# A change to a kernel

A Trainium2 kernel in Tile. Each change is traced through the code before it is run; then its result is given, and at the end why.

## The inputs

From the reference program:

~~~python
kernel_name = 'mk_adj_preln_d4_adj_512_17d222'
~~~

The reference program's inputs, by name, type and shape:

~~~text
x: float32 [128, 64, 512]
adj: float32 [128, 64, 64]
nodemask: float32 [128, 64]
L0_gnn_Wqk: float32 [512, 1024]
L0_gnn_Wv: float32 [512, 512]
L1_gnn_Wq_w: float32 [512, 512]
L1_gnn_Wq_b: float32 [512]
L1_gnn_Wk_w: float32 [512, 512]
L1_gnn_Wk_b: float32 [512]
L1_gnn_Wv_w: float32 [512, 512]
L1_gnn_Wv_b: float32 [512]
L2_gnn_Wq: float32 [512, 512]
L2_gnn_bq: float32 [512]
L2_gnn_Wk: float32 [512, 512]
L2_gnn_bk: float32 [512]
L2_gnn_Wv: float32 [512, 512]
L2_gnn_bv: float32 [512]
L2_gnn_Wo: float32 [512, 512]
L2_gnn_bo: float32 [512]
L3_gnn_Wv: float32 [512, 512]
L3_gnn_bv: float32 [512]
L3_gnn_aw: float32 [1024, 1]
L3_gnn_ab: float32 [1]
L3_gnn_Wk: float32 [3, 512, 512]
L3_gnn_bk: float32 [3, 512]
~~~

## The kernel

This version passes the check below. Lines that stand in the diff are not repeated here, as marked.

~~~python
from contextlib import ExitStack
import concourse.bass as bass
import concourse.tile as tile
from concourse import mybir
from concourse.masks import make_identity
from concourse._compat import with_exitstack
FP = mybir.dt.float32
FR = mybir.dt.float32r
AF = mybir.ActivationFunctionType
ALU = mybir.AluOpType
AX = mybir.AxisListType
P = 128
N = 64
D = 512
K = D // P
# ... lines 16 to 21 stand in the diff
        self.hi, self.lo = hi, lo
    def __getitem__(self, i):
        return Split(self.hi[i], self.lo[i])
@with_exitstack
def kernel_body(ctx: ExitStack, tc: tile.TileContext, a: dict, out: bass.AP):
    nc = tc.nc
    x_d, adj_d, adjT_d, mask_d = a["x"], a["adj"], a["adjT"], a["nodemask"]
    n_tok = x_d.shape[0]
    n_blk = n_tok // T
    const = ctx.enter_context(tc.tile_pool(name="const", bufs=1))
    wpool = ctx.enter_context(tc.tile_pool(name="weights", bufs=1))
    big = ctx.enter_context(tc.tile_pool(name="big", bufs=2))
    med = ctx.enter_context(tc.tile_pool(name="med", bufs=2))
    small = ctx.enter_context(tc.tile_pool(name="small", bufs=2))
    dram = ctx.enter_context(tc.tile_pool(name="dram", bufs=1, space=bass.MemoryType.DRAM))
    ps_tr = ctx.enter_context(tc.tile_pool(name="ps_tr", bufs=2, space=bass.MemoryType.PSUM))
    ps_mm = ctx.enter_context(tc.tile_pool(name="ps_mm", bufs=4, space=bass.MemoryType.PSUM))
    ps_sc = ctx.enter_context(tc.tile_pool(name="ps_sc", bufs=2, space=bass.MemoryType.PSUM))
    def psum(name: str, shape=None):
        return ps_mm.tile(shape or [P, D], FP, tag="mm", name=name)
    def matmul3(ps, u, v, start: bool, stop: bool):
        nc.tensor.matmul(ps, u.hi, v.hi, start=start, stop=False)
        nc.tensor.matmul(ps, u.hi, v.lo, start=False, stop=False)
        nc.tensor.matmul(ps, u.lo, v.hi, start=False, stop=stop)
    def split_into(s, src):
        nc.scalar.copy(s.hi, src)
        nc.vector.tensor_tensor(s.lo, src, s.hi.bitcast(FP), ALU.subtract)
    def split_tile(pool, shape, tag: str, name: str, **kw):
        return Split(
            pool.tile(shape, FR, tag=f"{tag}h", name=f"{name}h", **kw),
# ... lines 52 to 86 stand in the diff
    def weight(slot: int, name: str):
        w = weight_slot(slot, name)
        for k in range(K):
            split_into(w[:, k, :], raw(name, k))
        return w
    def column(name: str):
        c = const.tile([P, K], FP, tag=name, name=name)
        nc.scalar.dma_start(c, a[name])
        return c
    def row(slot: int, name: str, src=None):
        r = const.tile([P, D], FP, tag=f"row{slot}", name=f"row_{name}")
        nc.scalar.dma_start(r, (a[name] if src is None else src).to_broadcast([P, D]))
        return r
    def product_weight(slot: int, u: str, v: str, name: str):
        w = weight_slot(slot, name)
        pm = [psum(f"pw_{name}_{m}") for m in range(K)]
        for k in range(K):
            uk, vk = raw(u, k), raw(v, k)
            for m in range(K):
                nc.tensor.matmul(
                    pm[m], uk[:, m * P : (m + 1) * P], vk, start=(k == 0), stop=(k == K - 1)
                )
        for m in range(K):
            split_into(w[:, m, :], pm[m])
        return w
    def spread(c, name: str):
        s = med.tile([P, K, P], FP, tag="h", name=f"spread_{name}")
        nc.vector.tensor_copy(s, c.unsqueeze(2).to_broadcast([P, K, P]))
        return s
    def rows_of(cs, w: str, name: str):
        ss = [spread(c, f"{name}{i}") for i, c in enumerate(cs)]
        ps = [psum(f"row_{name}{i}") for i in range(len(cs))]
        for k in range(K):
            wk = raw(w, k)
            for s, p in zip(ss, ps):
                nc.tensor.matmul(p, s[:, k, :], wk, start=(k == 0), stop=(k == K - 1))
        return ps
    ident = const.tile([P, P], FP, tag="ident", name="ident")
    make_identity(nc, ident)
    ones_bd = const.tile([P, P], FP, tag="ones_bd", name="ones_bd")
    nc.gpsimd.memset(ones_bd, 0.0)
# ... lines 128 to 134 stand in the diff
        s = split_tile(const, [P, TT, P], f"bd{i}", f"bd{i}")
        nc.gpsimd.memset(s.hi.bitcast(FP), 0.0)
# ... lines 137 to 143 stand in the diff
    turn = {"bd": 0, "pbd": 0}
# ... lines 145 to 157 stand in the diff
            m = mask_d[2 * TT * b : 2 * TT * (b + 1), :].rearrange("(t g) j -> g t j", g=2)
            for g in range(2):
                nc.sync.dma_start(
# ... lines 161 to 213 stand in the diff
            matmul3(pm, hT[:, k, t * P : (t + 1) * P], w[:, k, :], k == 0, stop and k == K - 1)
        return pm
    def products(uT, vT, name: str):
        ps = ps_sc.tile([P, TT, N], FP, tag="sc", name=f"sc_{name}")
        for t in range(TT):
            for k in range(K):
# ... lines 220 to 226 stand in the diff
    def normalised_bd(e, eps: float, name: str):
        den = ps_sc.tile([P, TT * N], FP, tag="sc", name=f"den_{name}")
        nc.tensor.matmul(den, ones_bd, e.rearrange("p t i -> p (t i)"), start=True, stop=True)
        r = small.tile([P, TT, N], FP, tag="r", name=f"r_{name}", bufs=2)
        rf = r.rearrange("p t i -> p (t i)")
        if eps:
            nc.vector.tensor_scalar(rf, den, eps, None, ALU.add)
            nc.vector.reciprocal(rf, rf)
        else:
            nc.vector.reciprocal(rf, den)
        nc.vector.tensor_tensor(r, e, r, ALU.mult)
        bd = next_of("bd", bds)
        for g in range(2):
# ... lines 240 to 250 stand in the diff
        nc.vector.tensor_reduce(wt, sa, AX.X, ALU.add)
        nc.vector.tensor_tensor(wt, wt, mcol[:, b * TT : (b + 1) * TT], ALU.mult)
        wT = ps_sc.tile([TT, 2, N], FP, tag="sc", name=f"wT_{b}")
        nc.tensor.transpose(wT.rearrange("t g i -> t (g i)"), wt, ident)
        mx = small.tile([TT, 2], FP, tag="mx0", name=f"mx0_{b}")
        nc.vector.tensor_reduce(mx, wT, AX.X, ALU.max)
        ex = small.tile([TT, 2, N], FP, tag="ex", name=f"ex_{b}")
        nc.vector.tensor_tensor(ex, wT, mx.unsqueeze(2).to_broadcast([TT, 2, N]), ALU.subtract)
        nc.scalar.activation(ex, ex, AF.Exp)
        tot = small.tile([TT, 2], FP, tag="tot", name=f"tot_{b}")
        nc.vector.tensor_reduce(tot, ex, AX.X, ALU.add)
        nc.vector.reciprocal(tot, tot)
        nc.vector.tensor_tensor(ex, ex, tot.unsqueeze(2).to_broadcast([TT, 2, N]), ALU.mult)
        pa = ps_sc.tile([P, TT], FP, tag="sc", name=f"pa_{b}")
# ... lines 265 to 285 stand in the diff
        vs = {}
        def values(t: int):
            v = vs[t] = split_tile(med, [P, D], "v", f"v1_{b}_{t}", bufs=4)
            split_into(v, project(hT, w["v"], t, f"v1_{b}"))
        def output(t: int):
# ... lines 291 to 364 stand in the diff
                for g in range(2):
                    h = slice(g * N, (g + 1) * N)
                    copy = nc.scalar.copy if par else nc.vector.tensor_copy
                    copy(pb[h, :, par, h], pt[par * N : (par + 1) * N, :, h])
        cT = {}
        def context(t: int):
            pc = psum(f"pc_{b}_{t}", [P, HP, P])
            for c in range(HP):
                for par in range(2):
                    f = (2 * c + par) * N
                    nc.tensor.matmul(
                        pc[par * N : (par + 1) * N, c, :],
                        vs[t][:, f : f + N], pbs[t][:, c, par, :],
                        start=True, stop=True,
                    )
            cT[t] = split_tile(med, [P, K, P], "v", f"cT_{b}_{t}", bufs=4)
            split_into(cT[t], pc)
        def output(t: int):
            po = psum(f"o2_{b}_{t}")
# ... lines 384 to 413 stand in the diff
            pm = project(hT, w[i], t, f"y{i}_{b}", stop=(i == 2))
            if i < 2:
                matmul3(pm, bd[:, t, :], y[t], False, True)
            if i:
                y[t] = split_tile(med, [P, D], "v", f"y{i}_{b}_{t}", bufs=4)
                split_into(y[t], pm)
            else:
# ... lines 421 to 434 stand in the diff
            nc.vector.tensor_tensor(
                z[h], pi[h, :, h], sj[h].unsqueeze(2).to_broadcast([N, TT, N]), ALU.add
            )
        e = small.tile([P, TT, N], FP, tag="e", name=f"e3_{b}")
# ... lines 439 to 468 stand in the diff
            for k in range(K):
                nc.tensor.matmul(
# ... lines 471 to 490 stand in the diff
    def weights2_add():
        r = row(2, "L2_bo")
        nc.vector.tensor_tensor(r, rows_of([column("L2_bv")], "L2_Wo", "bo")[0], r, ALU.add)
        add_rows[2] = r
    w3 = {}
    def weights3_rows():
        aw = const.tile([P, 2, K], FP, tag="aw", name="aw")
        nc.scalar.dma_start(aw, a["L3_aw"])
        bv = column("L3_bv")
        ab = const.tile([P, 1], FP, tag="ab", name="ab")
        nc.scalar.dma_start(ab, a["L3_ab"].to_broadcast([P, 1]))
        dot_rows[3] = []
        for i, pu in enumerate(rows_of([aw[:, 0, :], aw[:, 1, :]], "L3_WvT", "u")):
            u = const.tile([P, D], FP, tag=f"row{i}", name=f"u{i}")
            nc.vector.tensor_copy(u, pu)
            dot_rows[3].append(u)
        s = spread(bv, "bv3")
        pc = ps_sc.tile([P, 2], FP, tag="sc", name="pc3")
        for k in range(K):
            nc.tensor.matmul(pc, s[:, k, :], aw[:, :, k], start=(k == 0), stop=(k == K - 1))
        cc = const.tile([P, 2], FP, tag="cc", name="cc")
        nc.vector.tensor_copy(cc, pc)
        c = w3["c"] = const.tile([P, 1], FP, tag="c3", name="c3")
        nc.vector.tensor_tensor(c, cc[:, 0:1], cc[:, 1:2], ALU.add)
        nc.vector.tensor_tensor(c, c, ab, ALU.add)
        for i in range(1, 3):
            bi = med.tile([P, D], FP, tag="h", name=f"bk{i}")
            nc.scalar.dma_start(bi, a["L3_bk"][i : i + 1, :].to_broadcast([P, D]))
            nc.gpsimd.tensor_tensor(bs, bs, bi, ALU.add)
# ... lines 520 to 563 stand in the diff
    x = i["x"]
    g, n, d = x.shape
    return {
        "x": x.reshape(g * n, d),
        "adj": i["adj"].reshape(g * n, n),
        "adjT": i["adj"].transpose(0, 2, 1).reshape(g * n, n),
        "nodemask": i["nodemask"],
        "maskcol": i["nodemask"].reshape(g * n // P, P).T,
        "L0_WqT": i["L0_gnn_Wqk"][:, :D].T,
        "L0_WkT": i["L0_gnn_Wqk"][:, D:].T,
        "L0_Wv": i["L0_gnn_Wv"],
        "L1_Wq": i["L1_gnn_Wq_w"],
        "L1_Wk": i["L1_gnn_Wk_w"],
        "L1_Wv": i["L1_gnn_Wv_w"].T,
        "L1_bq": column(i["L1_gnn_Wq_b"]),
        "L1_bk": column(i["L1_gnn_Wk_b"]),
        "L1_bv": i["L1_gnn_Wv_b"].reshape(1, D),
        "L2_Wq": i["L2_gnn_Wq"].T,
        "L2_Wk": i["L2_gnn_Wk"].T,
        "L2_Wv": i["L2_gnn_Wv"].T,
        "L2_Wo": i["L2_gnn_Wo"].T,
        "L2_bq": column(i["L2_gnn_bq"]),
        "L2_bk": column(i["L2_gnn_bk"]),
        "L2_bv": column(i["L2_gnn_bv"]),
        "L2_bo": i["L2_gnn_bo"].reshape(1, D),
        "L3_WvT": i["L3_gnn_Wv"].T,
        "L3_bv": column(i["L3_gnn_bv"]),
        "L3_aw": i["L3_gnn_aw"].reshape(2, K, P).transpose(2, 0, 1),
        "L3_ab": i["L3_gnn_ab"].reshape(1, 1),
        "L3_Wk0": i["L3_gnn_Wk"][0],
        "L3_Wk1": i["L3_gnn_Wk"][1],
        "L3_Wk2": i["L3_gnn_Wk"][2],
        "L3_bk": i["L3_gnn_bk"],
    }
def kernel(**inputs):
    import numpy as _np
    import concourse.bacc as _bacc
    import concourse.tile as _tile
    from concourse import mybir as _mybir
    from concourse.bass_utils import run_bass_kernel_spmd as _run
    nc = _bacc.Bacc("TRN2", target_bir_lowering=False, num_devices=1)
    arrays, args = {}, {}
    for name, v in _laid_out({k: _np.asarray(v) for k, v in inputs.items()}).items():
        v = _np.ascontiguousarray(v)
        arrays[f"in_{name}_dram"] = v
        args[name] = nc.dram_tensor(
            f"in_{name}_dram", v.shape, _mybir.dt.from_np(v.dtype), kind="ExternalInput"
        ).ap()
    shape = inputs["x"].shape
    out = nc.dram_tensor("out_0_dram", (shape[0] * shape[1], shape[2]), FP, kind="ExternalOutput").ap()
    with _tile.TileContext(nc) as tc:
        kernel_body(tc, args, out)
    r = _run(nc, [arrays], core_ids=[0])
    return r.results[0]["out_0_dram"].reshape(shape)
~~~

## The check

Each version is built for the chip and then run in the instruction-level simulator with its race detector on. The run must end, and the outputs must be finite and agree with the reference within bounds. A version can fail by a data race, a semaphore race, a deadlock, NaN or inf, wrong values, a read of memory that it has not written, or a refusal by the build. The simulator fills memory that was never written with NaN and refuses most reads of bytes that still belong to an earlier tile. Tile gives a tile its slot at its first write; tiles of one tag take their slots in the order in which the code first writes them, while other ready work may be reordered; a deadlock over slots is found when the kernel is built. The race detector takes semaphore waits and drains, with what follows from them, as order. Queue order serves between TensorE's matmuls and transposes, except in the row-tile case below; on another engine it does not order a compute instruction's write after an earlier compute instruction's read, whatever the distance. It also counts as data races, when nothing orders them, two engines on one PSUM bank and 32-partition quadrant, reads included; two matmuls from different row tiles of one tiling mode into one bank and quadrant; and two Pool instructions in which different Q7 cores both read or both write the same 16 partitions, the cores being counted from each operand's start partition. A wait on an engine's compute instruction covers its earlier compute instructions. Most reads of SBUF or PSUM bytes last written under another tensor's name are refused, padding included.

## Change 1, to the kernel above

~~~diff
--- before.py
+++ after.py
@@ -16,6 +16,8 @@
 HP = 4
 TT = 4
 T = TT * P
+Q, B32 = 4, 32
+X_BUFS = 10
 EPS = 1e-5
 class Split:
     def __init__(self, hi, lo):
@@ -52,35 +54,28 @@
             pool.tile(shape, FR, tag=f"{tag}l", name=f"{name}l", **kw),
         )
     xs = {}
-    def load_x(l: int, b: int):
-        x = []
-        for t in range(TT):
-            i = b * TT + t
-            x.append(big.tile([P, D], FP, tag="x", name=f"x{l}_{i}", bufs=10))
-            nc.sync.dma_start(x[t], x_d[i * P : (i + 1) * P, :] if l == 0 else xs[l - 1, i])
+    def load_x(l: int, i: int, name: str = "x"):
+        if name == "xi":
+            x = med.tile([P, D], FR, tag="vl", name=f"{name}{l}_{i}", bufs=4).bitcast(FP)
+        else:
+            x = big.tile([P, D], FP, tag="x", name=f"{name}{l}_{i}", bufs=X_BUFS)
+        nc.sync.dma_start(x, x_d[i * P : (i + 1) * P, :] if l == 0 else xs[l, i])
         return x
     def load_adj(l: int, b: int):
         d = adj_d if l in (0, 2) else adjT_d
         t = med.tile([P, TT, N], FP, tag="adj", name=f"adj{l}_{b}", bufs=3)
         nc.sync.dma_start(t, d[b * T : (b + 1) * T, :].rearrange("(t p) j -> p t j", p=P))
         return t
-    def store_x(l: int, b: int, t: int, x):
-        i = b * TT + t
-        if l == 3:
-            dst = out[i * P : (i + 1) * P, :]
-        else:
-            dst = xs[l, i] = dram.tile([P, D], FP, tag=f"xs{l}_{i}", name=f"xs{l}_{i}")
-        nc.sync.dma_start(dst, x[t])
     n_raw = [0]
     def raw(name: str, k: int, cols: bool = False):
         n_raw[0] += 1
-        w = wpool.tile([P, D], FP, tag="raw", name=f"raw{n_raw[0]}_{name}_{k}", bufs=4)
+        w = wpool.tile([P, D], FP, tag="raw", name=f"raw{n_raw[0]}_{name}_{k}", bufs=3)
         c = slice(k * P, (k + 1) * P)
         if cols:
             w = w.rearrange("p (k c) -> p k c", k=K)
-            nc.scalar.dma_start(w, a[name][:, c].rearrange("(k p) c -> p k c", p=P))
+            nc.sync.dma_start(w, a[name][:, c].rearrange("(k p) c -> p k c", p=P))
         else:
-            nc.scalar.dma_start(w, a[name][c, :])
+            nc.sync.dma_start(w, a[name][c, :])
         return w
     def weight_slot(slot: int, name: str):
         return split_tile(wpool, [P, K, D], f"w{slot}", f"w_{name}")
@@ -128,7 +123,7 @@
     for g in range(2):
         h = slice(g * N, (g + 1) * N)
         nc.vector.memset(ones_bd[h, h], 1.0)
-    neghalf = const.tile([P, TT], FP, tag="neghalf", name="neghalf")
+    neghalf = const.tile([P, 1], FP, tag="neghalf", name="neghalf")
     nc.gpsimd.memset(neghalf, -0.5)
     bds = []
     for i in range(1):
@@ -137,7 +132,7 @@
         nc.gpsimd.memset(s.lo.bitcast(FP), 0.0)
         bds.append(s)
     pbds = []
-    for i in range(2):
+    for i in range(1):
         e = const.tile([P, HP, 2, P], FP, tag=f"pbd{i}", name=f"pbd{i}")
         nc.gpsimd.memset(e, 0.0)
         pbds.append(e)
@@ -145,13 +140,69 @@
     def next_of(kind: str, buffers):
         turn[kind] += 1
         return buffers[turn[kind] % len(buffers)]
+    dot_rows, add_rows = {}, {}
     class Block:
         pass
-    def prepare(l: int, b: int):
+    dots = {}
+    hqs = {}
+    def normalise(l: int, i: int, x):
+        n = f"{l}_{i}"
+        stats = small.tile([P, 6], FP, tag="stats", name=f"stats_{n}", bufs=2)
+        mv = small.tile([P, 2], FP, tag="mv", name=f"mv_{n}", bufs=2)
+        nc.vector.bn_stats(stats, x)
+        nc.vector.bn_aggr(mv, stats)
+        ve = small.tile([P, 1], FP, tag="ve", name=f"ve_{n}", bufs=2)
+        nc.vector.tensor_scalar(ve, mv[:, 1:2], EPS, None, ALU.add)
+        rstd = small.tile([P, 1], FP, tag="rstd", name=f"rstd_{n}", bufs=2)
+        nc.gpsimd.tensor_tensor(rstd, ve, neghalf, ALU.pow)
+        nmr = small.tile([P, 1], FP, tag="nmr", name=f"nmr_{n}", bufs=2)
+        nc.vector.scalar_tensor_tensor(nmr, mv[:, 0:1], -1.0, rstd, ALU.mult, ALU.mult)
+        h = med.tile([P, D], FP, tag="h", name=f"h_{n}")
+        nc.scalar.activation(h, x, AF.Relu, bias=nmr, scale=rstd)
+        if i == 0 and l in dot_rows:
+            dots[l] = const.tile([P, 2, n_tok // P], FP, tag="dots", name=f"dots{l}")
+        for j, r in enumerate(dot_rows.get(l, ())):
+            junk = med.tile([P, D], FP, tag="junk", name=f"junk_{n}_{j}", bufs=1)
+            nc.vector.tensor_tensor_reduce(
+                junk, h, r, 1.0, 0.0, ALU.mult, ALU.add, accum_out=dots[l][:, j, i : i + 1]
+            )
+        hq = med.tile([P, Q, K, B32], FP, tag="hq", name=f"hq_{n}")
+        nc.vector.transpose(hq, h.rearrange("p (k r f) -> p r k f", k=K, r=Q))
+        if i % TT == 0:
+            hqs[l, i // TT] = dram.tile(
+                [TT, Q, B32, Q, D // Q], FP, tag=f"hq{l}_{i // TT}", name=f"hq{l}_{i // TT}"
+            )
+        nc.sync.dma_start(
+            hqs[l, i // TT][i % TT].rearrange("q f r c -> (q f) (r c)"),
+            hq.rearrange("p r k c -> p (r k c)"),
+        )
+    finished = []
+    def finish(l: int, b: int, t: int, x):
+        i = b * TT + t
+        if l == 3:
+            nc.sync.dma_start(out[i * P : (i + 1) * P, :], x)
+        else:
+            finished.append((l, i, x))
+    def flush():
+        while finished:
+            prepare_next(*finished.pop(0))
+    def prepare_next(l: int, i: int, x):
+        normalise(l + 1, i, x)
+        if l + 1 in add_rows:
+            nc.gpsimd.tensor_tensor(x, x, add_rows[l + 1], ALU.add)
+        xs[l + 1, i] = dram.tile([P, D], FP, tag=f"xs{l + 1}_{i}", name=f"xs{l + 1}_{i}")
+        nc.sync.dma_start(xs[l + 1, i], x)
+    def load_block(l: int, b: int):
         s = Block()
         n = f"{l}_{b}"
         s.l, s.b, s.n = l, b, n
-        x = s.x = load_x(l, b)
+        hf = big.tile([P, K * T], FP, tag="hTf", name=f"hTf_{n}", bufs=2)
+        hf4 = hf.rearrange("p (a c) -> p a c", a=TT * Q)
+        for r in range(Q):
+            nc.scalar.dma_start(
+                hf4[r * B32 : (r + 1) * B32],
+                hqs[l, b][:, :, :, r, :].rearrange("t q f c -> f (t q) c"),
+            )
         s.adj = load_adj(l, b)
         if l == 0:
             mrow = med.tile([P, TT, N], FP, tag="mrow", name=f"mrow_{b}", bufs=1)
@@ -161,53 +212,29 @@
                     mrow[g * N : (g + 1) * N], m[g : g + 1].to_broadcast([N, TT, N])
                 )
             nc.vector.tensor_tensor(s.adj, s.adj, mrow, ALU.mult)
-        stats = small.tile([P, TT, 6], FP, tag="stats", name=f"stats_{n}", bufs=2)
-        mv = small.tile([P, TT, 2], FP, tag="mv", name=f"mv_{n}", bufs=2)
+        s.hTf = hf.rearrange("p (t q k c) -> p t q k c", t=TT, q=Q, k=K)
+        s.x = [load_x(l, b * TT + t) for t in range(TT)]
+        return s
+    def split_block(s):
+        hT = s.hT = split_tile(big, [P, K, T], "hT", f"hT_{s.n}")
         for t in range(TT):
-            nc.vector.bn_stats(stats[:, t, :], x[t])
-            nc.vector.bn_aggr(mv[:, t, :], stats[:, t, :])
-        ve = small.tile([P, TT], FP, tag="ve", name=f"ve_{n}", bufs=2)
-        nc.vector.tensor_scalar(ve, mv[:, :, 1], EPS, None, ALU.add)
-        rstd = small.tile([P, TT], FP, tag="rstd", name=f"rstd_{n}", bufs=2)
-        nc.gpsimd.tensor_tensor(rstd, ve, neghalf, ALU.pow)
-        nmr = small.tile([P, TT], FP, tag="nmr", name=f"nmr_{n}", bufs=2)
-        nc.vector.scalar_tensor_tensor(nmr, mv[:, :, 0], -1.0, rstd, ALU.mult, ALU.mult)
-        hT = s.hT = split_tile(big, [P, K, T], "hT", f"hT_{n}")
-        if l < 2:
-            s.hTf = big.tile([P, K, T], FP, tag="hTf", name=f"hTf_{n}", bufs=1)
-        if l in (1, 3):
-            s.dots = small.tile([P, 2, TT], FP, tag="dots", name=f"dots_{n}", bufs=2)
-        for t in range(TT):
-            h = med.tile([P, D], FP, tag="h", name=f"h_{n}_{t}")
-            nc.scalar.activation(
-                h, x[t], AF.Relu, bias=nmr[:, t : t + 1], scale=rstd[:, t : t + 1]
-            )
-            if l in (1, 3):
-                for i, r in enumerate(dot_rows[l]):
-                    junk = med.tile([P, D], FP, tag="junk", name=f"junk_{n}_{t}_{i}", bufs=1)
-                    nc.vector.tensor_tensor_reduce(
-                        junk, h, r, 1.0, 0.0, ALU.mult, ALU.add, accum_out=s.dots[:, i, t : t + 1]
-                    )
-            pt = ps_tr.tile([P, K, P], FP, tag="tr", name=f"tr_{n}_{t}")
-            for k in range(K):
-                nc.tensor.transpose(pt[:, k, :], h[:, k * P : (k + 1) * P], ident)
-            split_into(hT[:, :, t * P : (t + 1) * P], pt)
-            if l < 2:
-                nc.scalar.copy(s.hTf[:, :, t * P : (t + 1) * P], pt)
-            if l in (1, 2):
-                nc.gpsimd.tensor_tensor(x[t], x[t], add_rows[l], ALU.add)
-        return s
-    def project_T(hT, w, bias, tag: str, name: str):
-        y = big.tile([P, K, T], FP, tag=tag, name=f"{tag}_{name}", bufs=1)
-        for m in range(K):
-            pm = psum(f"pm_{tag}_{name}_{m}")
-            for k in range(K):
-                matmul3(pm, w[:, k, m * P : (m + 1) * P], hT[:, k, :], k == 0, k == K - 1)
-            if bias is None:
-                nc.scalar.copy(y[:, m, :], pm)
-            else:
-                nc.scalar.activation(y[:, m, :], pm, AF.Identity, bias=bias[:, m : m + 1])
-        return y
+            src = s.hTf[:, t].rearrange("p q k c -> p k q c")
+            c = slice(t * P, (t + 1) * P)
+            hi, lo = (
+                y[:, :, c].rearrange("p k (q c) -> p k q c", q=Q) for y in (hT.hi, hT.lo)
+            )
+            split_into(Split(hi, lo), src)
+    def feature_major(tag: str, name: str, bufs: int = 1):
+        y = big.tile([P, K * T], FP, tag=tag, name=f"{tag}_{name}", bufs=bufs)
+        return y.rearrange("p (k t) -> p k t", k=K)
+    def project_T(y, hT, w, bias, m: int, name: str):
+        pm = psum(f"pm_{name}_{m}")
+        for k in range(K):
+            matmul3(pm, w[:, k, m * P : (m + 1) * P], hT[:, k, :], k == 0, k == K - 1)
+        if bias is None:
+            nc.scalar.copy(y[:, m, :], pm)
+        else:
+            nc.scalar.activation(y[:, m, :], pm, AF.Identity, bias=bias[:, m : m + 1])
     def project(hT, w, t: int, name: str, stop: bool = True):
         pm = psum(f"pm_{name}_{t}")
         for k in range(K):
@@ -220,7 +247,8 @@
                 for g in range(2):
                     c = slice(t * P + g * N, t * P + (g + 1) * N)
                     nc.tensor.matmul(
-                        ps[g * N : (g + 1) * N, t, :], uT[:, k, c], vT[:, k, c],
+                        ps[g * N : (g + 1) * N, t, :].rearrange("p (q c) -> p q c", c=B32),
+                        uT[:, k, c], vT[:, t, 2 * g : 2 * g + 2, k, :],
                         start=(k == 0), stop=(k == K - 1),
                     )
         return ps
@@ -240,11 +268,15 @@
             h = slice(g * N, (g + 1) * N)
             split_into(bd[h, :, h], r[h])
         return bd
-    def layer0(s, w, between):
+    LATE = 9
+    def layer0(s, w, hook, fill):
         b, x, hT = s.b, s.x, s.hT
-        uT = project_T(hT, w["m"], None, "uT", s.n)
-        between(0)
+        hook(0)
+        uT = feature_major("uT", s.n)
+        for m in range(K):
+            project_T(uT, hT, w["m"], None, m, f"u_{s.n}")
         sc = products(uT, s.hTf, s.n)
+        hook(1)
         sa = small.tile([P, TT, N], FP, tag="e", name=f"sa_{b}")
         nc.vector.tensor_tensor(sa, sc, s.adj, ALU.mult)
         wt = small.tile([P, TT], FP, tag="w", name=f"w_{b}")
@@ -265,21 +297,29 @@
         nc.tensor.transpose(pa, ex.rearrange("t g i -> t (g i)"), ident[:TT, :TT])
         att = small.tile([P, TT], FP, tag="att", name=f"att_{b}")
         nc.vector.tensor_copy(att, pa)
+        late = []
         for t in range(TT):
             pv = project(hT, w["v"], t, f"v0_{b}")
             nc.vector.scalar_tensor_tensor(
                 x[t], pv, att[:, t : t + 1], x[t], ALU.mult, ALU.add
             )
-            store_x(0, b, t, x)
-            between(t + 1)
-    def layer1(s, w, between):
+            late.append(t)
+        hook(LATE)
+        for t in late:
+            finish(0, b, t, x[t])
+        return []
+    def layer1(s, w, hook, fill):
         b, x, hT = s.b, s.x, s.hT
-        uT = project_T(hT, w["m"], w["mb"], "uT", s.n)
-        between(0)
+        hook(0)
+        uT = feature_major("uT", s.n)
+        for m in range(K):
+            project_T(uT, hT, w["m"], w["mb"], m, f"u_{s.n}")
+            fill()
         sc = products(uT, s.hTf, s.n)
+        hook(1)
         e = small.tile([P, TT, N], FP, tag="e", name=f"e1_{b}")
         cj = small.tile([P, TT], FP, tag="w", name=f"cj_{b}")
-        nc.vector.tensor_scalar(cj, s.dots[:, 0, :], w["c"], None, ALU.add)
+        nc.vector.tensor_scalar(cj, dots[1][:, 0, b * TT : (b + 1) * TT], w["c"], None, ALU.add)
         nc.vector.tensor_tensor(e, sc, cj.unsqueeze(2).to_broadcast([P, TT, N]), ALU.add)
         nc.scalar.activation(e, e, AF.Exp)
         nc.vector.tensor_tensor(e, e, s.adj, ALU.mult)
@@ -291,74 +331,66 @@
             po = psum(f"po1_{b}_{t}")
             matmul3(po, bd[:, t, :], vs[t], True, True)
             nc.vector.tensor_tensor(x[t], po, x[t], ALU.add)
-            store_x(1, b, t, x)
+            finish(1, b, t, x[t])
         values(0)
-        between(1)
         values(1)
         bd = normalised_bd(e, 0.0, f"1_{b}")
-        between(2)
         values(2)
+        values(3)
+        hook(2)
+        hook(LATE)
         output(0)
-        between(3)
-        values(3)
         output(1)
-        between(4)
-        output(2)
-        output(3)
-    def layer2(s, w, between):
+        return [lambda: output(2), lambda: output(3)]
+    def layer2(s, w, hook, fill):
         b, x, hT = s.b, s.x, s.hT
-        qT = project_T(hT, w["q"], b2q, "uT", s.n)
-        kT = project_T(hT, w["k"], b2k, "hTf", s.n)
-        between(0)
+        hook(0)
+        qT = feature_major("uT", s.n)
+        kT = feature_major("hTf", f"k_{s.n}", bufs=2)
         es, vs = [], []
-        def scores(pair: int):
+        def q(c: int):
+            project_T(qT, hT, w["q"], b2q, c, f"q_{s.n}")
+        def k(c: int):
+            project_T(kT, hT, w["k"], b2k, c, f"k_{s.n}")
+        def scores(c: int):
             ss = [
-                ps_sc.tile([P, 2, HP, N], FP, tag="sc", name=f"s2_{b}_{pair}_{par}")
-                for par in range(2)
+                ps_sc.tile([P, TT, N], FP, tag="sc", name=f"s2_{b}_{c}_{par}") for par in range(2)
             ]
-            for i in range(2):
-                for c in range(HP):
-                    for g in range(2):
-                        t = 2 * pair + i
-                        tok = slice(t * P + g * N, t * P + (g + 1) * N)
-                        for par in range(2):
-                            f = slice(par * N, (par + 1) * N)
-                            nc.tensor.matmul(
-                                ss[par][g * N : (g + 1) * N, i, c, :],
-                                qT[f, c, tok], kT[f, c, tok],
-                                start=True, stop=True,
-                            )
-            e = med.tile([P, 2, HP, 2, N], FP, tag="e2", name=f"e2_{b}_{pair}", bufs=2)
-            adj = s.adj[:, 2 * pair : 2 * pair + 2, :]
+            for t in range(TT):
+                for g in range(2):
+                    tok = slice(t * P + g * N, t * P + (g + 1) * N)
+                    for par in range(2):
+                        f = slice(par * N, (par + 1) * N)
+                        nc.tensor.matmul(
+                            ss[par][g * N : (g + 1) * N, t, :], qT[f, c, tok], kT[f, c, tok],
+                            start=True, stop=True,
+                        )
+            e = med.tile([P, TT, 2, N], FP, tag="e2", name=f"e2_{b}_{c}", bufs=4)
             for par in range(2):
-                nc.vector.tensor_tensor(
-                    e[:, :, :, par, :], ss[par],
-                    adj.unsqueeze(2).to_broadcast([P, 2, HP, N]), ALU.mult,
-                )
-            ef = e.rearrange("p i c q j -> p (i c q) j")
-            mx = small.tile([P, 4 * HP], FP, tag="mx2", name=f"mx2_{b}_{pair}", bufs=2)
+                nc.vector.tensor_tensor(e[:, :, par, :], ss[par], s.adj, ALU.mult)
+            ef = e.rearrange("p t q j -> p (t q) j")
+            mx = small.tile([P, 2 * TT], FP, tag="mx2", name=f"mx2_{b}_{c}", bufs=2)
             nc.vector.tensor_reduce(mx, ef, AX.X, ALU.max)
             nc.vector.tensor_tensor(
-                ef, ef, mx.unsqueeze(2).to_broadcast([P, 4 * HP, N]), ALU.subtract
+                ef, ef, mx.unsqueeze(2).to_broadcast([P, 2 * TT, N]), ALU.subtract
             )
             nc.scalar.activation(ef, ef, AF.Exp, scale=0.25)
-            r = small.tile([P, 4 * HP], FP, tag="r2", name=f"r2_{b}_{pair}", bufs=2)
+            r = small.tile([P, 2 * TT], FP, tag="r2", name=f"r2_{b}_{c}", bufs=2)
             nc.vector.tensor_reduce(r, ef, AX.X, ALU.add)
             nc.vector.reciprocal(r, r)
-            nc.vector.tensor_tensor(ef, ef, r.unsqueeze(2).to_broadcast([P, 4 * HP, N]), ALU.mult)
+            nc.vector.tensor_tensor(ef, ef, r.unsqueeze(2).to_broadcast([P, 2 * TT, N]), ALU.mult)
             es.append(e)
         def values(t: int):
             pv = project(hT, w["v"], t, f"v2_{b}")
-            v = med.tile([P, D], FP, tag="vf", name=f"v2_{b}_{t}", bufs=3)
+            v = med.tile([P, D], FR, tag="vh", name=f"v2_{b}_{t}", bufs=4).bitcast(FP)
             nc.scalar.copy(v, pv)
             vs.append(v)
         pbs = {}
         def transposed(t: int):
-            e = es[t // 2]
             pt = ps_tr.tile([P, HP, P], FP, tag="tr", name=f"tr2_{b}_{t}")
             for c in range(HP):
                 nc.tensor.transpose(
-                    pt[:, c, :], e[:, t % 2, c, :, :].rearrange("p q j -> p (q j)"), ident
+                    pt[:, c, :], es[c][:, t, :, :].rearrange("p q j -> p (q j)"), ident
                 )
             pb = pbs[t] = next_of("pbd", pbds)
             for par in range(2):
@@ -384,30 +416,47 @@
             for k in range(K):
                 matmul3(po, cT[t][:, k, :], w["o"][:, k, :], k == 0, k == K - 1)
             nc.vector.tensor_tensor(x[t], po, x[t], ALU.add)
-            store_x(2, b, t, x)
+            finish(2, b, t, x[t])
+        def part1():
+            context(1)
+            transposed(2)
+            output(0)
+        def part2():
+            context(2)
+            transposed(3)
+            output(1)
+        def part3():
+            context(3)
+            output(2)
+        q(0)
+        fill()
+        k(0)
+        fill()
+        q(1)
+        fill()
         scores(0)
+        k(1)
+        fill()
+        q(2)
+        scores(1)
+        hook(1)
+        k(2)
+        q(3)
+        scores(2)
+        k(3)
         values(0)
+        scores(3)
+        hook(2)
         values(1)
-        scores(1)
-        between(1)
+        values(2)
         transposed(0)
-        values(2)
+        values(3)
+        hook(3)
+        hook(LATE)
         context(0)
         transposed(1)
-        output(0)
-        context(1)
-        between(2)
-        values(3)
-        transposed(2)
-        output(1)
-        between(3)
-        context(2)
-        transposed(3)
-        output(2)
-        between(4)
-        context(3)
-        output(3)
-    def layer3(s, w, between):
+        return [part1, part2, part3, lambda: output(3)]
+    def layer3(s, w, hook, fill):
         b, x, hT = s.b, s.x, s.hT
         y = {}
         def step(i: int, t: int, bd):
@@ -421,14 +470,14 @@
                 o = med.tile([P, D], FP, tag="h", name=f"o3_{b}_{t}")
                 nc.vector.tensor_tensor(o, pm, bs, ALU.add)
                 nc.vector.scalar_tensor_tensor(x[t], o, 0.0, x[t], ALU.max, ALU.add)
-                store_x(3, b, t, x)
+                finish(3, b, t, x[t])
         pi = ps_sc.tile([P, TT, P], FP, tag="sc", name=f"pi_{b}")
         for t in range(TT):
             nc.tensor.transpose(
-                pi[:, t, :], s.dots[:, 1, t : t + 1].to_broadcast([P, P]), ident
+                pi[:, t, :], dots[3][:, 1, b * TT + t : b * TT + t + 1].to_broadcast([P, P]), ident
             )
         sj = small.tile([P, TT], FP, tag="w", name=f"sj_{b}")
-        nc.vector.tensor_scalar(sj, s.dots[:, 0, :], w["c"], None, ALU.add)
+        nc.vector.tensor_scalar(sj, dots[3][:, 0, b * TT : (b + 1) * TT], w["c"], None, ALU.add)
         z = small.tile([P, TT, N], FP, tag="e", name=f"z_{b}")
         for g in range(2):
             h = slice(g * N, (g + 1) * N)
@@ -439,30 +488,38 @@
         nc.vector.scalar_tensor_tensor(e, z, 0.2, z, ALU.mult, ALU.max)
         nc.scalar.activation(e, e, AF.Exp)
         nc.vector.tensor_tensor(e, e, s.adj, ALU.mult)
+        if b == 0:
+            for i in range(TT):
+                fill()
         step(2, 0, None)
+        fill()
         step(2, 1, None)
+        fill()
+        hook(0)
         bd = normalised_bd(e, 1e-12, f"3_{b}")
-        between(0)
+        step(2, 2, None)
+        step(2, 3, None)
+        hook(LATE)
         step(1, 0, bd)
-        step(2, 2, None)
-        between(1)
         step(1, 1, bd)
         step(0, 0, bd)
-        step(2, 3, None)
-        between(2)
         step(1, 2, bd)
         step(0, 1, bd)
         step(1, 3, bd)
-        between(3)
-        step(0, 2, bd)
-        step(0, 3, bd)
-    dot_rows, add_rows = {}, {}
+        return [lambda: step(0, 2, bd), lambda: step(0, 3, bd)]
     first = {}
     def weights0():
         return {"m": product_weight(0, "L0_WqT", "L0_WkT", "m0"), "v": weight(1, "L0_Wv")}
+    w1 = {}
+    def weights1_rows():
+        bq = w1["bq"] = column("L1_bq")
+        r1 = const.tile([P, D], FP, tag="row0", name="r1")
+        nc.vector.tensor_copy(r1, rows_of([bq], "L1_Wk", "r1")[0])
+        dot_rows[1] = [r1]
+        add_rows[1] = row(1, "L1_bv")
     def weights1():
-        bq, bk = column("L1_bq"), column("L1_bk")
-        w = {"m": product_weight(2, "L1_Wk", "L1_Wq", "m1")}
+        bq, bk = w1["bq"], column("L1_bk")
+        w1["m"] = product_weight(2, "L1_Wk", "L1_Wq", "m1")
         pb = ps_sc.tile([P, K], FP, tag="sc", name="pmb")
         for m in range(K):
             wq = raw("L1_Wq", m, cols=True)
@@ -471,20 +528,15 @@
                     pb[:, m : m + 1], wq[:, k, :], bk[:, k : k + 1],
                     start=(k == 0), stop=(k == K - 1),
                 )
-        mb = w["mb"] = const.tile([P, K], FP, tag="mb", name="mb")
+        mb = w1["mb"] = const.tile([P, K], FP, tag="mb", name="mb")
         nc.vector.tensor_copy(mb, pb)
-        r1 = const.tile([P, D], FP, tag="row0", name="r1")
-        nc.vector.tensor_copy(r1, rows_of([bq], "L1_Wk", "r1")[0])
-        dot_rows[1] = [r1]
         s = spread(bq, "bq")
         pc = ps_sc.tile([P, 1], FP, tag="sc", name="pc1")
         for k in range(K):
             nc.tensor.matmul(pc, s[:, k, :], bk[:, k : k + 1], start=(k == 0), stop=(k == K - 1))
-        c = w["c"] = const.tile([P, 1], FP, tag="c1", name="c1")
+        c = w1["c"] = const.tile([P, 1], FP, tag="c1", name="c1")
         nc.vector.tensor_copy(c, pc)
-        w["v"] = weight(3, "L1_Wv")
-        add_rows[1] = row(1, "L1_bv")
-        return w
+        w1["v"] = weight(3, "L1_Wv")
     w2 = {}
     def weights2_qk():
         w2["q"], w2["k"] = weight(0, "L2_Wq"), weight(1, "L2_Wk")
@@ -520,44 +572,60 @@
     mcol = const.tile([P, n_tok // P], FP, tag="mcol", name="mcol")
     nc.sync.dma_start(mcol, a["maskcol"])
     nc.vector.tensor_scalar(mcol, mcol, float(D) ** -0.5, None, ALU.mult)
+    def normalise_input(b: int):
+        for t in range(TT):
+            i = b * TT + t
+            normalise(0, i, load_x(0, i, "xi"))
+    normalise_input(0)
     w0 = weights0()
-    s = prepare(0, 0)
+    s = load_block(0, 0)
+    split_block(s)
+    weights1_rows()
+    normalise_input(1)
     b2q, b2k = column("L2_bq"), column("L2_bk")
     bs = row(3, "L3_bk", a["L3_bk"][0:1, :])
     layers = (layer0, layer1, layer2, layer3)
-    w = {0: w0, 2: w2, 3: w3}
-    def set_w1():
-        w[1] = weights1()
+    w = (w0, w1, w2, w3)
     def put(d, key, slot, name):
         def f():
             d[key] = weight(slot, name)
         return f
     last = n_blk - 1
     hooks = {
-        (0, 1, 0): set_w1,
-        (1, 1, 0): weights2_qk,
-        (1, 3, 0): weights2_add,
-        (1, last, 0): put(w2, "v", 2, "L2_Wv"),
-        (1, last, TT): put(w2, "o", 3, "L2_Wo"),
-        (2, 3, 0): weights3_rows,
-        (2, last, 0): put(w3, 2, 0, "L3_Wk2"),
-        (2, last, 1): put(w3, 1, 1, "L3_Wk1"),
-        (2, last, 2): put(w3, 0, 2, "L3_Wk0"),
+        (0, 1, 1): [weights1],
+        (0, last - 1, 1): [weights2_add],
+        (1, 1, 1): [weights2_qk],
+        (1, last - 1, 1): [weights3_rows],
+        (1, last, 1): [put(w2, "v", 2, "L2_Wv")],
+        (1, last, 2): [put(w2, "o", 3, "L2_Wo")],
+        (2, last, 2): [put(w3, 2, 0, "L3_Wk2"), put(w3, 1, 1, "L3_Wk1")],
+        (2, last, 3): [put(w3, 0, 2, "L3_Wk0")],
     }
-    ahead = (0, 0, 0, 0)
+    left = []
+    def fill():
+        if left:
+            left.pop(0)()
     for l in range(4):
         for b in range(n_blk):
             nxt = []
-            def between(i: int):
-                if (l, b, i) in hooks:
-                    hooks[l, b, i]()
-                if i == ahead[l]:
-                    if b < last:
-                        nxt.append(prepare(l, b + 1))
-                    elif l < 3:
-                        nxt.append(prepare(l + 1, 0))
-            layers[l](s, w[l], between)
+            def hook(i: int):
+                for f in hooks.get((l, b, i), ()):
+                    f()
+                if (l, b) == (3, last):
+                    return
+                if i == 0:
+                    nxt.append(load_block(l, b + 1) if b < last else load_block(l + 1, 0))
+                elif i == LATE:
+                    split_block(nxt[0])
+                    if l == 0 and b + 2 < n_blk:
+                        normalise_input(b + 2)
+                    flush()
+            rest = layers[l](s, w[l], hook, fill)
+            assert not left
+            left.extend(rest)
             s = nxt[0] if nxt else None
+    while left:
+        fill()
 def _laid_out(i):
     def column(b):
         return b.reshape(K, P).T
~~~

### Trace

1. Hunks in order.
 - Constants `Q, B32 = 4, 32` and `X_BUFS`.
 - `load_x` per tile, with an "xi" form in tag `vl`; `store_x` removed; `raw` at 3 bufs on the sync queue; `neghalf` [P,1]; one `pbd` instead of two.
 - `prepare` is split into `normalise` (tags stats, mv, h, hq, DRAM hq), `load_block` (`hTf`, 2 bufs) and `split_block`. A VectorE transpose and a DRAM round trip replace the TensorE transposes.
 - `products` takes a five-dim `vT`.
 - The layers use `hook`, `fill` and returned closures; layer 2 works by feature chunk `c`; `v` moves to tag `vh`; `dots` becomes a const tile.
 - The hook table and the main loop are rewritten.

2. Layout. Does the DRAM trip give feature-major data? `h.rearrange("p (k r f) -> p r k f")` has f=32. Transposing 32x32 blocks gives hq[32q+f, r, k, c] = h[32q+c, 128k+32r+f]. The store writes hqs[t,q,f,r,(k c)]. The load for r=1 puts f into partitions 32..63, with (t q) as 16 groups of 128 columns. So hTf[32r+f, t, q, k, c] is feature 128k+32r+f of token 128t+32q+c, which is feature 128k+p. All four r cover 128 partitions and 16*128 = 2048 columns, so every byte is written. The Trainium skill gives the VectorE transpose as 32x32 blocks, SBUF to SBUF, which is the form used; it does not say how many free dims the builder's call accepts.

3. Consumers. `split_block` views source and destination both as [P,4,4,32], with matching k, q, c. Are three free dims legal for `tensor_tensor`? The removed `adj.unsqueeze(2).to_broadcast([P, 2, HP, N])` operand was already three unmergeable free dims in passing code. In `products`, `vT[:, t, 2 * g : 2 * g + 2, k, :]` is 2x32 = 64 tokens of half g, and the output is viewed as 2x32. The shapes match.

4. Are hqs and xs written before each load is traced? `load_block(l+1, 0)` is at (l,last) hook 0. The inputs have 128 * 64 = 8192 tokens and T is 512, so n_blk is 16 and last = 15, hence last > 3. Layer 0 block 0 finishes after its LATE and is flushed at (0,1). Layer 2 block 0 outputs run in block 1's fills and are flushed at (2,1) LATE. A layer's last block is flushed at (l+1,0) LATE, and its load is at (l+1,last-1) hook 0, later. `load_block(1,1)` at (1,0) needs block 1, flushed at (0,2). All exist. New hook keys such as (0,1,1) and (0,last-1,1) are distinct for last > 3.

5. Fill counts. Layer 1 returns 2 closures and the next layer 1 block fills 4 times. Layer 2 has fills after q(0), k(0), q(1), k(1): four for four closures. Layer 3 block 0 fills four times before `step(2, 0, None)`; later blocks have two for two. `assert not left` holds; (3,last)'s two run in the closing loop.

6. Can tag `x` deadlock at 10 slots? At hook(0) of block b the live tiles are 4 of b-1 awaiting flush, 4 of b, and 4 loads of b+1: 12. The third load waits for the first b-1 tile to be released by the flush at LATE(b). That flush needs x of b-1, h, hq, small tiles and DRAM, none of which depends on x of b+1. `split_block(nxt[0])` reads only hTf. Other ready work may pass the waiting loads, so the wait ends.

7. `hTf`, two slots. Layer 2 first writes run hTf(b+1), k_b, hTf(b+2), k_(b+1). hTf(b+1) is released by the split at LATE(b), and k_b by `scores(3)`. At the layer 1 to 2 change, hTf(1,last) goes after `products` and hTf(2,0) after LATE. No cycle.

8. Tag `vh`, four slots. v2_0..3 fill it. cT0 needs a slot: `context(0)` reads vs[0] into `pc` before `split_into(cT[t], pc)`, so v2_0 frees first; cT1..3 follow the same way. The next block's values follow all four fills, hence output(3). In layer 3, deferred y1_2 and y1_3 hold two slots; step(2,0) takes one, a fill releases one, step(2,1) takes another. xi uses `vl` only during setup and layer 0.

9. Single buffers. `pbd`: transposed(1) follows context(0), transposed(2) follows context(1), transposed(3) follows context(2), and the off-diagonal zeros are never overwritten. `bd`: the deferred outputs run before the next `normalised_bd`. `e2`: part2's transposed(3) is the second fill, while scores(0) follows the third. `dots`: dots[3] is first written at (2,1) LATE, after layer 1's last cj.

10. Weights and rows. `L2_Wv` goes to slot 2 at (1,last,1), after the project_T loop that read w1["m"]; `L2_Wo` to slot 3 at hook 2, after values(3). Slots 0 and 1 are reloaded at (2,last,2) after k(3), slot 2 after values(3). Slot 3 is left for deferred output(3). u0 and u1 replace row0 and row1 at (1,last-1,1), after the last layer 1 normalise at (1,0). `add_rows[2]` is set in layer 0, before the first flush to layer 2.

11. PSUM. `scores` puts par 0 and par 1, two row tiles, into separate `sc` tiles, so separate banks. weights1 at hook(1) has the score tile plus `pb`, then `pc1`; `pb` is released by the `mb` copy. `products` uses K=128 only.

12. Space. hTf +8192, hq +4096, raw -2048, pbd -4096, vf -6144: zero. e2 keeps 4x2048 against 2x4096. The stats, mx2 and r2 tiles shrink; `dots` grows by 8 bytes per 128 tokens. A full total is not formed here, but the change is near nil.

13. Weighing. No slot cycle, missing producer or wrong index is found. The riskiest new access is the VectorE transpose with its DRAM trip; the `"t q f c -> f (t q) c"` load closes its layout. What remains is builder acceptance of that four-dim transpose and the tight space. The forecast is a pass.

Verdict before the run: it passes the check (chance of passing: 76 in 100).

### Result

The version passed the check.

## Why change 1 passed

A near version deadlocked:

~~~text
DeadlockException: Deadlock detected!
Tile x0_7_386 (needed by I-387, InstDMACopy from kernel.py::59) is waiting for a slot of tag 'x' of pool 'big' (bufs=7); all of that tag's slots are held by x0_0_255, x0_1_257, x0_2_259, x0_3_261, x0_4_380, x0_5_382, x0_6_384.
If the tiles on a line above must be live at the same time, raise bufs= for their tag or give some of them another tag.
  line 658, in kernel: with _tile.TileContext(nc, linearize=True) as tc:
~~~

From that version to this one (the hunks that bear on the fault; 7 others are left out):

~~~diff
--- before.py
+++ after.py
@@ -56,5 +56,8 @@
     xs = {}
     def load_x(l: int, i: int, name: str = "x"):
-        x = big.tile([P, D], FP, tag=name, name=f"{name}{l}_{i}", bufs=3 if name == "xi" else 7)
+        if name == "xi":
+            x = med.tile([P, D], FR, tag="vl", name=f"{name}{l}_{i}", bufs=4).bitcast(FP)
+        else:
+            x = big.tile([P, D], FP, tag="x", name=f"{name}{l}_{i}", bufs=X_BUFS)
         nc.sync.dma_start(x, x_d[i * P : (i + 1) * P, :] if l == 0 else xs[l, i])
         return x
@@ -174,9 +177,15 @@
             hq.rearrange("p r k c -> p (r k c)"),
         )
+    finished = []
     def finish(l: int, b: int, t: int, x):
         i = b * TT + t
         if l == 3:
             nc.sync.dma_start(out[i * P : (i + 1) * P, :], x)
-            return
+        else:
+            finished.append((l, i, x))
+    def flush():
+        while finished:
+            prepare_next(*finished.pop(0))
+    def prepare_next(l: int, i: int, x):
         normalise(l + 1, i, x)
         if l + 1 in add_rows:
@@ -205,5 +214,8 @@
             nc.vector.tensor_tensor(s.adj, s.adj, mrow, ALU.mult)
         s.hTf = hf.rearrange("p (t q k c) -> p t q k c", t=TT, q=Q, k=K)
-        hT = s.hT = split_tile(big, [P, K, T], "hT", f"hT_{n}")
+        s.x = [load_x(l, b * TT + t) for t in range(TT)]
+        return s
+    def split_block(s):
+        hT = s.hT = split_tile(big, [P, K, T], "hT", f"hT_{s.n}")
         for t in range(TT):
             src = s.hTf[:, t].rearrange("p q k c -> p k q c")
@@ -213,6 +225,4 @@
             )
             split_into(Split(hi, lo), src)
-        s.x = [load_x(l, b * TT + t) for t in range(TT)]
-        return s
     def feature_major(tag: str, name: str, bufs: int = 1):
         y = big.tile([P, K * T], FP, tag=tag, name=f"{tag}_{name}", bufs=bufs)
@@ -292,4 +304,7 @@
                 x[t], pv, att[:, t : t + 1], x[t], ALU.mult, ALU.add
             )
+            late.append(t)
+        hook(LATE)
+        for t in late:
             finish(0, b, t, x[t])
         return []
@@ -593,8 +612,13 @@
                 for f in hooks.get((l, b, i), ()):
                     f()
-                if i == 0 and (l, b) != (3, last):
+                if (l, b) == (3, last):
+                    return
+                if i == 0:
                     nxt.append(load_block(l, b + 1) if b < last else load_block(l + 1, 0))
+                elif i == LATE:
+                    split_block(nxt[0])
                     if l == 0 and b + 2 < n_blk:
                         normalise_input(b + 2)
+                    flush()
             rest = layers[l](s, w[l], hook, fill)
             assert not left
@@ -656,5 +680,5 @@
     shape = inputs["x"].shape
     out = nc.dram_tensor("out_0_dram", (shape[0] * shape[1], shape[2]), FP, kind="ExternalOutput").ap()
-    with _tile.TileContext(nc, linearize=True) as tc:
+    with _tile.TileContext(nc) as tc:
         kernel_body(tc, args, out)
     r = _run(nc, [arrays], core_ids=[0])
~~~

The likeliest break was tag `x`. `load_block` loads four tiles of the next block at `hook(0)`, while the current block's four are still live.

In the near version `x` had 7 slots, its `finish` went on to `normalise` at once, and the context was built with `linearize=True`. Its message lists `x0_0` to `x0_3` and `x0_4` to `x0_6` as holders, with `x0_7` waiting: 4 + 4 = 8 tiles for 7 slots. The holders of block 0 are released only by work written after that load. Under a linear order the load likely could not be passed.

This version has `X_BUFS = 10`, which covers those 8. Its `finished.append((l, i, x))`, together with the outputs that layers 1 and 2 return as closures for the next block's fills, keeps a third group alive, so from the second block of layer 0 to the first block of layer 3 4 + 4 + 4 = 12 tiles are wanted, and slots alone do not suffice. `with _tile.TileContext(nc) as tc:` lets ready work go ahead of the waiting loads, and `flush()` needs none of the tiles being loaded, so slots come free. Ten slots with `linearize=True`, and seven without it, were not run.

The rule, that a tile waits until a holder of its tag is released, comes from the message. The near version was stopped while building, so nothing reached a chip.

The trace in hindsight. Step 6 counts too high in layer 3 after block 0: there `finish` stores to `out` and both fills run before `hook(0)`, so 8 tiles are wanted, not 12, which leaves the forecast as it was. Step 6 decided the case: it counted 4 + 4 + 4 = 12 tiles against 10 slots, saw that the third load waits, and closed it because the flush needs no tile of block b+1. That is the hazard the near version met in smaller form, though step 13 named the VectorE transpose as the riskiest access. The fill counts of step 5 and the byte sum of step 12 (8192 + 4096 - 2048 - 4096 - 6144 = 0) recount correctly. The pass settles the two doubts left in step 13: the builder accepts the transpose call, and the space suffices. Step 12 formed no full total and rested on the change being near nil.

To carry over. When loads for the next block are hoisted and the release of earlier tiles is deferred, count the live tiles of the tag against its bufs; where they exceed it, check that the releasing work needs none of the waiting tiles and that the context lets it run ahead of them.
